# Gated delta-rule attention layer followed by a lookup-table-weight feed-forward block

A Trainium2 kernel in raw Bass, and a series of changes to it. Each change is traced through the code, then its result is given.

The kernel runs in two phases, an attention phase over NU = 64 units w (16 key heads times 4 batches) and a feed-forward phase, with barriers between them. In the attention phase each engine has its own program, returned as a start and a loop, and the programs run at different offsets in w so that one unit's loads overlap another's matmuls and vector work. Buffers such as m.X, m.AT, m.GB and m.TAB exist twice and are picked by w % 2; decay tables, triangular blocks and decoded weights pass through internal DRAM tensors. Apart from the barriers and each engine's own program order, order comes from semaphores: producers add to named counts, and the wrapper class Engine emits a wait only when the value asked for exceeds what that engine has already waited for. The feed-forward phase reuses some counts and finishes most of the reciprocal square roots of its normalisations on GpSimd.

## The inputs

The reference program's inputs, by name, type and shape:

~~~text
L0_attn_x: float32 [4, 1024, 256]
L0_attn_W_qkv: float32 [8192, 256]
L0_attn_W_z: float32 [4096, 256]
L0_attn_W_b: float32 [32, 256]
L0_attn_W_a: float32 [32, 256]
L0_attn_W_out: float32 [256, 4096]
L0_attn_conv_w: float32 [8192, 4]
L0_attn_dt_bias: float32 [32]
L0_attn_A_log: float32 [32]
L0_attn_norm_w: float32 [128]
L0_ffn_lut: float32 [16]
L0_ffn_gate_idx: int32 [688, 256]
L0_ffn_up_idx: int32 [688, 256]
L0_ffn_down_idx: int32 [256, 688]
~~~

## The kernel

This version passes the check below. Parts that the changes do not touch are left out, as marked.

~~~python
from contextlib import ExitStack
import numpy as np
import concourse.bass as bass
from concourse import mybir
F32 = mybir.dt.float32
I32 = mybir.dt.int32
ALU = mybir.AluOpType
ACT = mybir.ActivationFunctionType
AXIS = mybir.AxisListType
NB, S, HID = 4, 1024, 256
T = NB * S
NT = T // 128
KH, VH, D = 16, 32, 128
CH = 8
NU = KH * NB
NQ = 4 * NU
INTER, LUT = 688, 16
FT = (INTER + 127) // 128
FM = 128 * (FT - 1)
FR = INTER - FM
HC = 2 * FM + 64 + FR
GUC = 2 * HC
WCOLS = GUC + FT * HID
WC = WCOLS // KH
GUK = -(-GUC // WC)
GUN = 2 * FT - 1
MAGIC = 1597463007.0
EG, NEG, EGLB, EGLS, ROWJ = range(5)
SUB = 62
class Engine:
    def __init__(self, eng):
        self.eng = eng
        self.met = {}
    def wait_ge(self, sem, n):
        key = str(sem)
        if n > self.met.get(key, 0):
            self.eng.wait_ge(sem, n)
            self.met[key] = n
class Bag:
    pass
def by(t, n):
    return t.rearrange("p (u t) -> p u t", u=n)
def flat(t):
    return t.rearrange("p u t -> p (u t)")
def split(t):
    return t.rearrange("p (c r) t -> p c r t", c=2)
def inside(w):
    return 0 <= w < NU
def tile_count(w, t):
    return 4 * w + t
EARLY = (("tpq", 0, 0), ("tpq", 0, 1), ("tpk", 0, 0), ("tpk", 0, 1), ("kq", 0, 0), ("kq", 0, 1), ("kq", 0, 2),
         ("kq", 0, 3), ("tpv", 0, 0), ("tpv", 0, 1), ("tpv", 0, 2), ("tpv", 0, 3), ("tpq", 1, 0), ("tpq", 1, 1),
         ("tpk", 1, 0), ("tpk", 1, 1), ("kq", 1, 0), ("kq", 1, 1), ("kq", 1, 2), ("kq", 1, 3))
TURN = (("tpv", 1, 0), ("tpv", 1, 1), ("tpv", 1, 2), ("tpv", 1, 3), ("tpq", 2, 0), ("tpq", 2, 1), ("tpk", 2, 0),
# ... lines 55 to 64 left out
STRIP = strip_counts()
def newton(q, sem, n, t, y, tmp):
    q.wait_ge(sem, n)
    q.eng.tensor_scalar(y.bitcast(I32), t.bitcast(I32), -0.5, MAGIC, ALU.mult, ALU.add).then_inc(sem, 1)
    for i in range(3):
        q.wait_ge(sem, n + 4 * i + 1)
        q.eng.tensor_tensor(tmp, y, y, ALU.mult).then_inc(sem, 1)
        q.wait_ge(sem, n + 4 * i + 2)
        q.eng.tensor_tensor(tmp, tmp, t, ALU.mult).then_inc(sem, 1)
        q.wait_ge(sem, n + 4 * i + 3)
        q.eng.tensor_scalar(tmp, tmp, -0.5, 1.5, ALU.mult, ALU.add).then_inc(sem, 1)
        q.wait_ge(sem, n + 4 * i + 4)
        q.eng.tensor_tensor(y, y, tmp, ALU.mult).then_inc(sem, 1)
def tab(p, kind, h=None):
    v = p.tabs[kind].rearrange("p (k t r) -> p t k r", k=KH, t=NT)
    return v if h is None else v[:, 16 * h:16 * h + 16]
def cols(ap):
    return ap.rearrange("p t (k r) -> p t k r", r=2)
def main_sp(nc, s, g, m, p, dr):
    sp, q = Engine(nc.sync), nc.sync
    def ldw(w, t):
        if not inside(w):
            return
        if w:
            sp.wait_ge(s["pj"], 2 * tile_count(w - 1, t) + 2)
        q.dma_start(m.W[:, :, t, :], dr.wqkv[w % KH, :, :, t, :]).then_inc(s["dw%d" % t], 16)
    def ldz(w):
        if not inside(w):
            return
        sp.wait_ge(s["tabw"], 80)
        sp.wait_ge(s["z"], 4 * (w - 1))
        sp.wait_ge(s["dwz"], 16 * w)
        q.dma_start(m.Wz[:, w % 2], dr.wz[w % KH]).then_inc(s["dwz"], 16)
    def ldo(w):
        if not inside(w):
            return
        sp.wait_ge(s["tabw"], 80)
        sp.wait_ge(s["op"], 4 * (w - 1))
        sp.wait_ge(s["dwo"], 16 * w)
        q.dma_start(m.Wo[:, w % 2], dr.wo[w % KH]).then_inc(s["dwo"], 16)
    def ldg(w):
        if not inside(w):
            return
        kh, b = w % KH, w // KH
        sp.wait_ge(s["g3a"], 16)
        if w > 1:
            sp.wait_ge(s["strip"], STRIP["kq", w - 2, 3] + 1)
        q.dma_start(m.GB[w % 2][:].rearrange("p r c t -> p r (c t)"),
                    dr.gcd[32 * b + 2 * kh:32 * b + 2 * kh + 2, :].unsqueeze(0).to_broadcast([128, 2, S])).then_inc(s["dg"], 16)
        if w:
            sp.wait_ge(s["tabw"], 80)
            sp.wait_ge(s["dec"], 4 * (w - 1))
            q.dma_start(m.AB[w % 2][:], dr.abd[kh, :, b * CH:(b + 1) * CH, :]).then_inc(s["dg"], 16)
    def ldt(w):
        if not inside(w):
            return
        b = w // KH
        sp.wait_ge(s["tabw"], 80)
        sp.wait_ge(s["S"], CH * (w - 1))
        sp.wait_ge(s["core"], CH * (w - 1))
        sp.wait_ge(s["EB"], w - 1)
        sp.wait_ge(s["dt"], 16 * w)
        q.dma_start(m.TAB[w % 2][:], dr.tabd[w % KH, :, :, b * CH:(b + 1) * CH, :]).then_inc(s["dt"], 16)
    def ldx(w):
        if not inside(w) or w % KH or w < 2 * KH:
            return
        b = w // KH
        sp.wait_ge(s["z"], 4 * KH * (b - 1))
        sp.wait_ge(s["dx"], 16 * (b - 2))
        q.dma_start(m.xnT[:, b % 2], dr.xnd[b]).then_inc(s["dx"], 16)
# ... lines 135 to 139 left out
            sp.wait_ge(s["oacc"], 4 * (w + 1))
            q.dma_start(dr.accd[b], m.OACC[:, b % 2]).then_inc(s["doa"], 16)
        if b == 2:
            sp.wait_ge(s["z"], 4 * (w + 1))
            sp.wait_ge(s["doa"], 16)
            q.dma_start(g.A[:, 0:CH], dr.accd[0]).then_inc(s["da0"], 16)
    def xo(w, h):
        if not inside(w):
            return
        sp.wait_ge(s["x"], 4 * w + 2 * h + 2)
        sp.wait_ge(s["dxl"], 32 * w)
        for i in range(4):
            q.dma_start(dr.xb[i, 8 * h:8 * h + 8].rearrange("u a b -> a u b"),
                        m.X[w % 2][32 * i:32 * i + 32, 8 * h:8 * h + 8, 32 * i:32 * i + 32]).then_inc(s["dxo"], 16)
    def ui(w):
        if not inside(w):
            return
        sp.wait_ge(s["sub"], SUB * w)
        sp.wait_ge(s["duo"], 32 * w)
        q.dma_start(m.UL[:], dr.c_u0).then_inc(s["dui"], 16)
    def xl(w):
        if not inside(w):
            return
        sp.wait_ge(s["sub"], SUB * w)
        sp.wait_ge(s["tabw"], 80)
        sp.wait_ge(s["dxo"], 128 * (w + 1))
        for h in range(2):
            q.dma_start(m.XL[64 * h:64 * h + 64], dr.xb.rearrange("i u a b -> (i u) a b")).then_inc(s["dxl"], 16)
    def uo(w):
        if not inside(w):
            return
        sp.wait_ge(s["sub"], SUB * (w + 1))
        sp.wait_ge(s["dn"], 64 * w)
        for h in range(2):
            q.dma_start(dr.ub[:, :, h], m.UL[64 * h:64 * h + 64]).then_inc(s["duo"], 16)
    def nl(w):
        if not inside(w):
            return
        sp.wait_ge(s["duo"], 32 * (w + 1))
        sp.wait_ge(s["vn"], CH * (w - 1))
        for i in range(4):
            q.dma_start(m.N1[w % 2][32 * i:32 * i + 32, :, 32 * i:32 * i + 32],
                        dr.ub[16 * i:16 * i + 16].rearrange("u m h j -> (m h) u j")).then_inc(s["dn"], 16)
    def index(w):
        if not inside(w) or w % 4:
            return
        r = w // 4
        sp.wait_ge(s["lm"], LUT * r)
        q.dma_start(m.ix[:], dr.widx[r]).then_inc(s["dix"], 16)
    def decoded(w):
        if not inside(w) or w % 4 != 3:
            return
        r = w // 4
        sp.wait_ge(s["la"], 15 * (r + 1))
        q.dma_start(dr.wtd[r], m.wd[:]).then_inc(s["dwd"], 16)
    def start():
        q.dma_start(p.X[0], dr.x.rearrange("(n p) h -> p n h", p=128)[:, 0:8, :]).then_inc(s["x0"], 16)
        q.dma_start(g.cf[:], dr.c_f32[:, 0:129]).then_inc(s["cf"], 16)
        ldw(0, 0)
        ldw(0, 1)
        q.dma_start(m.CW[:], dr.convw.rearrange("k p t j -> p k t j")).then_inc(s["cwl"], 16)
        for j in range(1, 4):
            q.dma_start(p.X[j], dr.x.rearrange("(n p) h -> p n h", p=128)[:, 8 * j:8 * j + 8, :]).then_inc(s[f"x{j}"], 16)
        q.dma_start(p.wb, dr.wba).then_inc(s["wb"], 16)
        ldw(0, 2)
        ldw(0, 3)
        q.dma_start(p.hd[:, 0:1], dr.dtb).then_inc(s["hd"], 16)
        q.dma_start(p.hd[:, 1:2], dr.alog).then_inc(s["al"], 16)
        q.dma_start(p.reset, dr.c_reset).then_inc(s["reset"], 16)
        q.dma_start(p.last127, dr.c_f32[:, 129:257]).then_inc(s["l127"], 16)
        q.dma_start(g.mask, dr.c_mask).then_inc(s["cb"], 16)
        q.dma_start(m.nw[:], dr.normw).then_inc(s["nwl"], 16)
        q.dma_start(m.lc[:], dr.lut.to_broadcast([128, LUT])).then_inc(s["lcl"], 16)
        for b in range(2, NB):
            sp.wait_ge(s["xt0"], 4 * b + 4)
            q.dma_start(dr.xnd[b], p.xnT[b]).then_inc(s["xnw"], 16)
        sp.wait_ge(s["gst"], 5)
        q.dma_start(dr.gcd, p.ra).then_inc(s["g3a"], 16)
        ldg(0)
        for sem, n in (("cb", 16), ("lcl", 16), ("nws", 1), ("xnw", 32)):
            sp.wait_ge(s[sem], n)
    def loop():
        ldx(0)
        ldx(1)
        index(0)
        ldw(1, 1)
        ui(0)
        xo(0, 0)
        xo(0, 1)
        xl(0)
        ldg(1)
        ldw(1, 2)
        ldw(1, 3)
        ldx(2)
        ldw(1, 0)
        index(1)
        ldz(0)
        ldt(0)
        decoded(0)
        uo(0)
        ldw(2, 1)
        nl(0)
        ldg(2)
        ui(1)
        xo(1, 0)
        xo(1, 1)
        xl(1)
        ldw(2, 2)
        ldw(2, 3)
        ldx(3)
        ldo(0)
        ldw(2, 0)
        for u in range(NU + 2):
            index(u + 2)
            ldz(u + 1)
            ldt(u + 1)
            decoded(u + 1)
            ldg(u + 3)
            uo(u + 1)
            ldw(u + 3, 1)
            sto(u - 2)
            nl(u + 1)
            ui(u + 2)
            xo(u + 2, 0)
            xo(u + 2, 1)
            xl(u + 2)
            ldw(u + 3, 2)
            ldw(u + 3, 3)
            ldx(u + 4)
            ldo(u + 1)
            ldw(u + 3, 0)
        sp.wait_ge(s["dwd"], 16 * KH)
        sp.wait_ge(s["doa"], 32)
    return start, loop
def main_pe(nc, s, g, m, p, bk):
# ... lines 275 to 348 left out
    def low(w, u):
        bank = (bk.mr, bk.ml)[u // CH]
        return t.matmul(bank[64:128, u % CH * 64:(u % CH + 1) * 64], m.X[w % 2][0:64, u, 64:128], m.VL[0:64, u, :],
                        start=True, stop=True)
    def up(w, u):
        bank = (bk.mr, bk.ml)[u // CH]
        return t.matmul(bank[0:64, u % CH * 64:(u % CH + 1) * 64], m.Y2[64:128, u % CH, :], m.N1[w % 2][64:128, u, 64:128],
                        start=True, stop=True)
# ... lines 357 to 373 left out
    def m4(w):
        if not inside(w):
            return
        pe.wait_ge(s["y2"], 2 * w + 2)
        for u in range(CH, 2 * CH):
            ins = up(w, u)
        ins.then_inc(s["m4"], 1)
# ... lines 381 to 410 left out
    def sup(w, c):
        if not inside(w):
            return
        k = CH * w + c
        pe.wait_ge(s["VS"], k + 1)
        t.matmul(bk.kv[:, 0:256], m.K[w % 3][:, c, :], m.VS[:].rearrange("p r d -> p (r d)"),
                 start=True, stop=True).then_inc(s["sup"], 1)
# ... lines 418 to 447 left out
    def op(w, q):
        if not inside(w):
            return
        n = 4 * w + q
        pe.wait_ge(s["NT"], n + 1)
        pe.wait_ge(s["dwo"], 16 * (w + 1))
        for c in range(2):
# ... lines 455 to 458 left out
    def start():
# ... lines 460 to 477 left out
        pe.wait_ge(s["wb"], 16)
        pe.wait_ge(s["xt0"], NT // 2)
        rows = (bk.ml, bk.mr, bk.kv, bk.qa)
        for part in range(2):
# ... lines 482 to 491 left out
        for h in range(2):
            tpk(0, h)
    def tables():
        banks = (bk.out, bk.ml, bk.mr, bk.kv)
        for k, (row, ready) in enumerate(((p.ra, "gst"), (p.rb, "bst"))):
# ... lines 497 to 619 left out
def main_dve(nc, s, g, m, p, bk):
    dv, v = Engine(nc.vector), nc.vector
    def cvk(w, t, d):
        if not inside(w):
            return
        i = tile_count(w, t)
        if d == 1:
            dv.wait_ge(s["cv0"], i + 1)
        else:
            dv.wait_ge(s["cvk"], 3 * i + d - 1)
        v.scalar_tensor_tensor(m.CV[:, t, d:S], bk.pp[:, 0:S - d], m.CW[:, w % KH, t, 3 - d:4 - d], m.CV[:, t, d:S],
                               ALU.mult, ALU.add).then_inc(s["cvk"], 1)
# ... lines 632 to 651 left out
    def x(w, q):
        if not inside(w):
            return
        n = 4 * w + q
        kk = bk.strip[:].rearrange("p (c w t) -> p c w t", c=2, w=2)[:, :, 1, :]
        dv.wait_ge(s["kq"], n + 1)
        dv.wait_ge(s["m3"], 2 * (w - 2) + q // 2 + 1)
        dv.wait_ge(s["kss"], 5 * w + 4)
        dv.wait_ge(s["dec"], n + 1)
        for c in range(2):
            ins = v.scalar_tensor_tensor(m.X[w % 2][:, 4 * q + 2 * c:4 * q + 2 * c + 2, :], kk[:, c].unsqueeze(1).to_broadcast([128, 2, 128]),
                                         m.RHO[w % 2][:, 2 * q + c:2 * q + c + 1], m.GB[w % 2][:, :, 2 * q + c, :],
                                         ALU.mult, ALU.mult)
        ins.then_inc(s["x"], 1)
    def gmd(w, r):
        if not inside(w):
            return
        dv.wait_ge(s["dg"], 16 + 32 * w)
        v.tensor_tensor(m.GB[w % 2][:, r], m.GB[w % 2][:, r], g.mask.unsqueeze(1).to_broadcast([128, CH, 128]),
                        ALU.add).then_inc(s["gmd"], 1)
    def att(w, q):
        if not inside(w):
            return
        n = 4 * w + q
        qk = bk.strip[:].rearrange("p (c w t) -> p c w t", c=2, w=2)[:, :, 0, :]
        dv.wait_ge(s["at"], CH * (w - 2) + 2 * q + 2)
        dv.wait_ge(s["dec"], n + 1)
        dv.wait_ge(s["kss"], 5 * w + 4)
        for c in range(2):
            ins = v.scalar_tensor_tensor(m.AT[w % 2][:, 4 * q + 2 * c:4 * q + 2 * c + 2, :], qk[:, c].unsqueeze(1).to_broadcast([128, 2, 128]),
                                         m.RHO[w % 2][:, 2 * q + c:2 * q + c + 1], m.GB[w % 2][:, :, 2 * q + c, :],
                                         ALU.mult, ALU.mult)
        ins.then_inc(s["strip"], 1)
# ... lines 685 to 693 left out
    def y1r(w):
        if not inside(w):
            return
        dv.wait_ge(s["m1"], 2 * w + 2)
        dv.wait_ge(s["m2"], 2 * w)
        v.tensor_scalar(m.Y1[96:128], by(bk.mr[96:128, :], 16), -1.0, None, ALU.mult).then_inc(s["y1r"], 1)
    def v10(w):
        if not inside(w):
            return
        dv.wait_ge(s["u12"], 2 * w + 1)
        v.transpose(m.VL[32:64, :, 0:32], m.N1[w % 2][0:32, :, 32:64]).then_inc(s["v10"], 1)
    def ulr(w, h):
        if not inside(w):
            return
        dv.wait_ge(s["m4"], 2 * w + h + 1)
        v.tensor_copy(m.N1[w % 2][0:64, 8 * h:8 * h + 8, 64:128], by((bk.mr, bk.ml)[h][0:64, :], 8)).then_inc(s["ulr"], 1)
# ... lines 710 to 773 left out
    def oacc(w, q):
# ... lines 775 to 782 left out
        else:
            dv.wait_ge(s["oacc"], n - 3)
            v.tensor_tensor(o, o, by(bk.out[:], 2), ALU.add).then_inc(s["oacc"], 1)
    def lm(w, q):
        if not inside(w):
            return
        k = 4 * w + q
        r, i = k // LUT, k % LUT
        dv.wait_ge(s["ixf"], r + 1)
        if i == 0:
            dv.wait_ge(s["dwd"], 16 * r)
        dv.wait_ge(s["la"], 15 * r + max(0, i - 1))
        v.tensor_scalar((m.wv if i else m.wd)[:], m.ix[:].bitcast(F32), float(i), m.lc[:, i:i + 1], ALU.is_equal,
                        ALU.mult).then_inc(s["lm"], 1)
    def start():
        def stats(j, n0, n1):
# ... lines 799 to 804 left out
            dv.wait_ge(s["mv"], n1)
            v.tensor_scalar(p.var[:, n0:n1], p.mv[:, n0:n1, 1], 1e-5, None, ALU.add).then_inc(s["rsq"], 1)
            newton(dv, s["rsq"], 14 * j + 1, p.var[:, n0:n1], p.rstd[:, n0:n1], p.tn[:, n0:n1])
            dv.wait_ge(s["rsq"], 14 * j + 14)
# ... lines 809 to 840 left out
        dv.wait_ge(s["gst"], 5)
        dv.wait_ge(s["bst"], 2)
        v.tensor_tensor(p.rb, p.rb, p.ra, ALU.subtract).then_inc(s["bst"], 1)
    def tables():
        dv.wait_ge(s["col"], 4)
        v.tensor_copy(m.AB[0][:], p.BT[:, 0:CH, 0:2]).then_inc(s["ab"], 1)
        for r in range(2):
            gmd(0, r)
        v.tensor_copy(tab(p, ROWJ), cols(p.BT)).then_inc(s["dtab"], 1)
        for h, pb in enumerate((bk.qa, bk.out)):
            dv.wait_ge(s["glp"], h + 1)
            v.tensor_tensor(p.DL[:, 16 * h:16 * h + 16, :], pb[:].rearrange("p (t h) -> p t h", h=32),
                            p.BT[:, 16 * h:16 * h + 16, :], ALU.add).then_inc(s["dl"], 1)
        dv.wait_ge(s["egt"], 1)
        v.tensor_scalar(tab(p, NEG), tab(p, EG), -1.0, None, ALU.mult).then_inc(s["dtab"], 1)
    def loop():
        kred(0)
        tables()
        x(0, 0)
        att(0, 0)
        x(0, 1)
        att(0, 1)
        x(0, 2)
        att(0, 2)
        lm(0, 0)
        cvk(0, 2, 1)
        cvk(0, 2, 2)
        cvk(0, 2, 3)
        x(0, 3)
        lm(0, 1)
        att(0, 3)
        cvk(0, 3, 1)
        lm(0, 2)
        cvk(0, 3, 2)
        cvk(0, 3, 3)
        lm(0, 3)
        gmd(1, 0)
        gmd(1, 1)
        for u in range(NU + 2):
            state(u - 1, 0)
            core(u - 1, 0)
            r_(u - 1, 1)
            nrm(u - 2, 3)
            state(u - 1, 1)
            core(u - 1, 1)
            r_(u - 1, 2)
            cvk(u + 1, 0, 1)
            red(u - 1, 0)
            cvk(u + 1, 0, 2)
            oacc(u - 2, 3)
            state(u - 1, 2)
            core(u - 1, 2)
            seed(u - 1, 0)
            cvk(u + 1, 0, 3)
            r_(u - 1, 3)
# ... lines 896 to 907 left out
            core(u - 1, 4)
            lm(u + 1, 0)
            r_(u - 1, 5)
            kred(u + 1)
            x(u + 1, 0)
            att(u + 1, 0)
            state(u - 1, 5)
            core(u - 1, 5)
            nrm(u - 1, 1)
            r_(u - 1, 6)
            x(u + 1, 1)
            att(u + 1, 1)
            red(u - 1, 2)
            vt(u)
# ... lines 922 to 951 left out
def main_act(nc, s, g, m, p, bk):
# ... lines 953 to 975 left out
    def kt(w):
        if not inside(w):
            return
        ac.wait_ge(s["cvk"], 3 * tile_count(w, 1) + 3)
        ac.wait_ge(s["ks"], CH * (w - 2))
        a.activation(m.QK[:, 3 + w % 3, :], m.CV[:, 1, :], ACT.Silu).then_inc(s["kt"], 1)
    def qsq(w, h):
        if not inside(w):
            return
        ac.wait_ge(s["tpq"], 2 * w + h + 1)
        a.activation(m.CV[:, 0, 512 * h:512 * h + 512], bk.strip[:], ACT.Square).then_inc(s["strip"], 1)
    def kev(w, h):
        if not inside(w):
            return
        ac.wait_ge(s["tpk"], 2 * w + h + 1)
        ac.wait_ge(s["sup"], CH * (w - 2))
        a.activation(m.K[w % 3][:, 4 * h:4 * h + 4, :], by(bk.strip[:], 4), ACT.Silu).then_inc(s["strip"], 1)
    def ksq(w):
        if not inside(w):
            return
        ac.wait_ge(s["kt"], w + 1)
        ac.wait_ge(s["strip"], STRIP["tpk", w, 1] + 1)
        a.activation(by(m.CV[:, 1, :], CH), m.K[w % 3][:], ACT.Square).then_inc(s["ksq"], 1)
    def vev(w, r, h):
# ... lines 1000 to 1002 left out
        if w < 2:
            ac.wait_ge(s["tabw"], 80)
        ac.wait_ge(s["R"], CH * (w - 2) + 4 * h + 4)
        a.activation(m.V[w % 2][:, 4 * h:4 * h + 4, r, :], by(bk.strip[:], 4), ACT.Silu).then_inc(s["strip"], 1)
# ... lines 1007 to 1020 left out
    def y1l(w):
        if not inside(w):
            return
        ac.wait_ge(s["m1"], 2 * w + 2)
        ac.wait_ge(s["m2"], 2 * w)
        a.activation(m.Y1[32:64], by(bk.ml[32:64, :], 16), ACT.Copy, scale=-1.0).then_inc(s["y1l"], 1)
    def u12l(w):
        if not inside(w):
            return
        ac.wait_ge(s["m2"], 2 * w + 2)
        a.activation(m.N1[w % 2][0:32, :, 32:64], by(bk.ml[0:32, :], 16), ACT.Copy).then_inc(s["u12"], 1)
    def u12r(w):
        if not inside(w):
            return
        ac.wait_ge(s["m2"], 2 * w + 2)
        a.activation(m.N1[w % 2][64:96, :, 96:128], by(bk.mr[64:96, :], 16), ACT.Copy).then_inc(s["u12"], 1)
    def y2(w, h):
        if not inside(w):
            return
        ac.wait_ge(s["m3"], 2 * w + h + 1)
        ac.wait_ge(s["m4"], 2 * w + h)
        a.activation(m.Y2[64:128], by((bk.mr, bk.ml)[h][64:128, :], 8), ACT.Copy, scale=-1.0).then_inc(s["y2"], 1)
# ... lines 1043 to 1070 left out
    def sz(w, q):
        if not inside(w):
            return
        n = 4 * w + q
        ac.wait_ge(s["z"], n + 1)
        a.activation(bk.out[:], bk.out[:], ACT.Silu).then_inc(s["SZ"], 1)
# ... lines 1077 to 1083 left out
    def nt(w, q):
        if not inside(w):
            return
        n = 4 * w + q
        ac.wait_ge(s["ctp"], n + 1)
        ac.wait_ge(s["op"], n)
        a.activation(m.NTr[:], by(bk.out[:], 4), ACT.Copy, scale=m.nw[:, 0:1]).then_inc(s["NT"], 1)
    def start():
        banks = (bk.out, bk.ml, bk.mr, bk.kv)
        rows = (bk.ml, bk.mr, bk.kv, bk.qa)
        def xt(b):
            for j in range(4 * b, 4 * b + 4):
                ac.wait_ge(s["xtp"], j + 1)
                a.activation(p.xnT[b][:, :, 256 * (j % 4):256 * (j % 4) + 256], banks[j % 4][:].rearrange("p (h t) -> p h t", h=2),
                             ACT.Copy).then_inc(s["xt0"], 1)
# ... lines 1099 to 1125 left out
        ksq(0)
    def tables():
        banks = (bk.out, bk.ml, bk.mr, bk.kv)
        for k, col in enumerate((p.GC, p.BT)):
# ... lines 1130 to 1134 left out
        ac.wait_ge(s["col"], 2)
        a.activation(tab(p, EG), cols(p.GC), ACT.Exp).then_inc(s["egt"], 1)
        for h, pb in enumerate((bk.qa, bk.out)):
            ac.wait_ge(s["dl"], h + 1)
            a.activation(tab(p, EGLS, h), cols(pb[:].rearrange("p (t h) -> p t h", h=32)),
                         ACT.Exp).then_inc(s["egt"], 1)
        for i in range(4):
            dec(0, i)
        a.activation(tab(p, EGLB), cols(p.DL), ACT.Exp).then_inc(s["egt"], 1)
    def loop():
        tables()
# ... lines 1146 to 1211 left out
    return start, loop
def newton_pool(po, sem, n, t, y, tmp):
    for i in range(3):
        po.wait_ge(sem, n + 4 * i)
        po.eng.tensor_tensor(tmp, y, y, ALU.mult).then_inc(sem, 1)
        po.wait_ge(sem, n + 4 * i + 1)
        po.eng.tensor_tensor(tmp, tmp, t, ALU.mult).then_inc(sem, 1)
        po.wait_ge(sem, n + 4 * i + 2)
        po.eng.tensor_scalar(tmp, tmp, -0.5, 1.5, ALU.mult, ALU.add).then_inc(sem, 1)
        po.wait_ge(sem, n + 4 * i + 3)
        po.eng.tensor_tensor(y, y, tmp, ALU.mult).then_inc(sem, 1)
def main_pool(nc, s, g, m, p, dr):
    po, gp = Engine(nc.gpsimd), nc.gpsimd
    def sub(w, k):
# ... lines 1226 to 1231 left out
        gp.tensor_tensor(m.TM[:, 0:a, 0:b], m.UL[:, 0:a, k:k + 1].to_broadcast([128, a, b]),
                        m.XL[:, k, k + 1:32].unsqueeze(1).to_broadcast([128, a, b]), ALU.mult).then_inc(s["sub"], 1)
        po.wait_ge(s["sub"], i + 1)
        gp.tensor_tensor(m.UL[:, 0:a, k + 1:32], m.UL[:, 0:a, k + 1:32], m.TM[:, 0:a, 0:b], ALU.subtract).then_inc(s["sub"], 1)
    def nk(w):
        if not inside(w):
# ... lines 1238 to 1240 left out
        po.wait_ge(s["nk"], 13 * w + 12)
        gp.tensor_tensor(m.RK[w % 2][:], m.RK[w % 2][:], m.SS[:, CH:2 * CH], ALU.mult).then_inc(s["nk"], 1)
    def ng(w):
        if not inside(w):
# ... lines 1245 to 1247 left out
        po.wait_ge(s["VS"], CH * (w - 1))
        gp.tensor_tensor(m.EB[w % 2][:], m.TAB[w % 2][:, EGLB, :, :], m.RHO[w % 2][:].unsqueeze(2).to_broadcast([128, CH, 2]),
                        ALU.mult).then_inc(s["EB"], 1)
    def gm(w, r):
        if not inside(w):
            return
        po.wait_ge(s["dg"], 16 + 32 * w)
        gp.tensor_tensor(m.GB[w % 2][:, r], m.GB[w % 2][:, r], g.mask.unsqueeze(1).to_broadcast([128, CH, 128]),
                        ALU.add).then_inc(s["gm"], 1)
    def vsc(w, h):
# ... lines 1258 to 1261 left out
        po.wait_ge(s["strip"], max(STRIP["tpv", w, h], STRIP["tpv", w, 2 + h]) + 1)
        gp.tensor_tensor(rows, rows, m.RK[w % 2][:, 4 * h:4 * h + 4].unsqueeze(2).to_broadcast([128, 4, 256]),
                        ALU.mult).then_inc(s["VP"], 1)
    def tv(w, q):
# ... lines 1266 to 1269 left out
        po.wait_ge(s["on"], 12 * n)
        gp.tensor_tensor(by(m.tv[:], 2), by(m.SC[n % 2][:], 2),
                        m.EQ[w % 4][:, 2 * q:2 * q + 2].unsqueeze(2).to_broadcast([128, 2, 2]), ALU.add).then_inc(s["tv"], 1)
    def on(w, q):
        if not inside(w):
            return
        n = 4 * w + q
        po.wait_ge(s["oy"], n + 1)
        newton_pool(po, s["on"], 12 * n, m.tv[:], m.ty[:], m.tt[:])
    def ixf(w):
        if not inside(w) or w % 4:
            return
        po.wait_ge(s["dix"], 16 * (w // 4 + 1))
        gp.tensor_copy(m.ix[:].bitcast(F32), m.ix[:]).then_inc(s["ixf"], 1)
    def la(w, q):
        if not inside(w):
            return
        k = 4 * w + q
        r, i = k // LUT, k % LUT
        if i:
            po.wait_ge(s["la"], 15 * r + i - 1)
            po.wait_ge(s["lm"], k + 1)
            gp.tensor_tensor(m.wd[:], m.wd[:], m.wv[:], ALU.add).then_inc(s["la"], 1)
    def start():
        po.wait_ge(s["xtp"], NT // 2)
        gp.memset(m.N1[0][:], 0.0)
        gp.memset(m.N1[1][:], 0.0)
    def tables():
        po.wait_ge(s["egt"], 4)
        po.wait_ge(s["dtab"], 2)
        for k in range(4):
            gp.dma_start(dr.tabd[:, :, k].rearrange("k p t r -> p k (t r)"),
                        p.tabs[k].rearrange("p (k x) -> p k x", k=KH)).then_inc(s["tabw"], 16)
        gp.dma_start(dr.abd.rearrange("k p t r -> p k (t r)"),
                    p.tabs[ROWJ].rearrange("p (k x) -> p k x", k=KH)).then_inc(s["tabw"], 16)
    def loop():
        nk(0)
        tables()
        ixf(0)
        la(0, 0)
        la(0, 1)
        la(0, 2)
        sub(0, 0)
        sub(0, 1)
        sub(0, 2)
        sub(0, 3)
        sub(0, 4)
        sub(0, 5)
        sub(0, 6)
        sub(0, 7)
        sub(0, 8)
        sub(0, 9)
        sub(0, 10)
        sub(0, 11)
        sub(0, 12)
        sub(0, 13)
        la(0, 3)
        ng(0)
        sub(0, 14)
        sub(0, 15)
        ixf(1)
        sub(0, 16)
# ... lines 1332 to 1405 left out
def ffn_dve(nc, s, g, f, bk):
    dv, v = Engine(nc.vector), nc.vector
    def stats(i, j, src):
# ... lines 1409 to 1414 left out
        dv.wait_ge(s[f"nm{i}"], 4 * j + 4)
        v.tensor_scalar(f.var[:, i, js], f.mv[:, i, js, 1], 1e-5, None, ALU.add).then_inc(s[f"nv{i}"], 1)
        dv.wait_ge(s[f"nv{i}"], 2 * j + 1)
        v.tensor_scalar(f.rstd[:, i, js].bitcast(I32), f.var[:, i, js].bitcast(I32), -0.5, MAGIC, ALU.mult,
                        ALU.add).then_inc(s[f"nv{i}"], 1)
    def out(i, j, src, fin):
        dv.wait_ge(s[f"np{i}"], 12 * j + 12)
        for n in range(4 * j, 4 * j + 4):
            v.tensor_scalar(fin[:, n, :], src[:, n, :], f.mv[:, i, n, 0:1], f.rstd[:, i, n:n + 1],
                            ALU.subtract, ALU.mult).then_inc(s[f"nx{i}"], 1)
    def s1(j):
        if j < 4:
            dv.wait_ge(s["da%d" % (j // 2)], 16)
        stats(0, j, f.A)
    def o1(j):
        js = slice(4 * j, 4 * j + 4)
        out(0, j, f.A, f.A)
        dv.wait_ge(s["nx0"], 4 * j + 4)
        dv.wait_ge(s[f"x{j // 2}"], 32)
        v.tensor_tensor(f.A[:, js, :], f.A[:, js, :], f.xs[:, js, :], ALU.add).then_inc(s["x1f"], 1)
    def s2(j):
        dv.wait_ge(s["x1f"], j + 1)
        stats(1, j, f.A)
    def o2(j):
        out(1, j, f.A, f.xs)
    def s3(b):
        dv.wait_ge(s["fo"], 2 * b + 2)
        stats(2, b, f.F)
    def o3(b):
        js = slice(4 * b, 4 * b + 4)
        out(2, b, f.F, f.F)
        dv.wait_ge(s["nx2"], 4 * b + 4)
        v.tensor_tensor(f.F[:, js, :], f.F[:, js, :], f.A[:, js, :], ALU.add).then_inc(s["o"], 1)
    def gate(b, t):
        i = b * FT + t
# ... lines 1450 to 1459 left out
    def last(k):
# ... lines 1461 to 1468 left out
        dv.wait_ge(s["nm2"], n0 + 2)
        v.tensor_scalar(f.var[:, 2, js], f.mv[:, 2, js, 1], 1e-5, None, ALU.add).then_inc(s["nl"], 1)
        newton(dv, s["nl"], 14 * k + 1, f.var[:, 2, js], f.rstd[:, 2, js], f.tn[:, js])
        dv.wait_ge(s["nl"], 14 * k + 14)
        for n in range(n0, n0 + 2):
            v.tensor_scalar(f.F[:, n, :], f.F[:, n, :], f.mv[:, 2, n, 0:1], f.rstd[:, 2, n:n + 1],
                            ALU.subtract, ALU.mult).then_inc(s["nx2"], 1)
        dv.wait_ge(s["nx2"], n0 + 2)
        v.tensor_tensor(f.F[:, js, :], f.F[:, js, :], f.A[:, js, :], ALU.add).then_inc(s["o"], 1)
    s1(0)
    s1(1)
# ... lines 1480 to 1488 left out
            s1(b + 2)
        gate(b, 1)
        if b >= 2:
            s3(b - 2)
        gate(b, 2)
        if b < 6:
            o1(b + 2)
            s2(b + 2)
        gate(b, 3)
        if b >= 2:
            o3(b - 2)
        gate(b, 4)
        if b < 6:
            o2(b + 2)
        gate(b, 5)
    s3(6)
    o3(6)
    last(0)
    last(1)
def ffn_pool(nc, s, f):
    po, gp = Engine(nc.gpsimd), nc.gpsimd
    def root(i, j):
        js = slice(4 * j, 4 * j + 4)
        po.wait_ge(s[f"nv{i}"], 2 * j + 2)
        newton_pool(po, s[f"np{i}"], 12 * j, f.var[:, i, js], f.rstd[:, i, js], f.tp[:, i, js])
    for hb in f.hb:
        gp.memset(hb[:, FT - 1, :], 0.0).then_inc(s["hz"], 1)
    root(0, 0)
    root(0, 1)
    root(1, 0)
    root(1, 1)
    for b in range(8):
        if b < 6:
            root(0, b + 2)
        if b >= 2:
            root(2, b - 2)
        if b < 6:
            root(1, b + 2)
    root(2, 6)
def ffn_pe(nc, s, g, f, bk):
    pe = Engine(nc.tensor)
    def transposes(j):
        for i in (2 * j, 2 * j + 1):
            pb = bk.all[i % 2]
            pe.wait_ge(s["nx1"], 2 * i + 2)
            pe.wait_ge(s["xt0"], NT // 2 + i - 1)
            for k in range(2):
                for h in range(2):
                    ins = nc.tensor.transpose(pb[:, (2 * h + k) * 128:(2 * h + k + 1) * 128],
                                              f.xs[:, 2 * i + k, h * 128:(h + 1) * 128], g.ident)
            ins.then_inc(s["xtp"], 1)
    def gate_up(b, t):
        i = b * FT + t
        pe.wait_ge(s["ws"], 16)
        pe.wait_ge(s["xt0"], NT // 2 + 2 * b + 2)
        pe.wait_ge(s["h"], i - 1)
        if t == FT - 1:
# ... lines 1546 to 1578 left out
def ffn_act(nc, s, g, f, bk):
    ac, a = Engine(nc.scalar), nc.scalar
    def xt(j):
        for i in (2 * j, 2 * j + 1):
            ac.wait_ge(s["xtp"], NT // 2 + i + 1)
            a.activation(f.xnT[:, :, i * 256:(i + 1) * 256], bk.all[i % 2][:].rearrange("p (h t) -> p h t", h=2),
                         ACT.Copy).then_inc(s["xt0"], 1)
# ... lines 1586 to 1593 left out
    def fo(b, k):
        ac.wait_ge(s["dp"], 4 * b + 2 * k + 2)
        a.activation(f.F[:, 4 * b + 2 * k:4 * b + 2 * k + 2, :], bk.all[6 + k][:].rearrange("p (c n) -> p c n", c=2),
                     ACT.Copy).then_inc(s["fo"], 1)
# ... lines 1598 to 1613 left out
    def xs(j):
        nc.sync.dma_start(f.xs[:, 8 * j:8 * j + 8, :],
                          dr.x.rearrange("(n p) h -> p n h", p=128)[:, 8 * j:8 * j + 8, :]).then_inc(s[f"x{j}"], 16)
    def ws(sem, k0, k1):
        nc.sync.dma_start(f.ws[:].rearrange("p (k c) -> p k c", k=KH)[:, k0:k1],
                          dr.wtd[k0:k1].rearrange("k p c -> p k c")).then_inc(s[sem], 16)
# ... lines 1620 to 1631 left out
SEMS = ("cf", "x0", "x1", "x2", "x3", "cb", "wb", "l127", "hd", "al", "reset", "xnw", "g3a", "tabw",
# ... lines 1633 to 1641 left out
def program(nc, x, wqkv, wz, wo, convw, wba, dtb, alog, normw, lut, widx,
            c_f32, c_mask, c_reset, c_u0, out):
    with ExitStack() as ctx:
        s = {k: ctx.enter_context(nc.semaphore("s_" + k)) for k in SEMS}
# ... lines 1646 to 1649 left out
        dr.tabd = nc.dram_tensor("tabd", (KH, 128, 4, NT, 2), F32, kind="Internal").ap()
        dr.abd = nc.dram_tensor("abd", (KH, 128, NT, 2), F32, kind="Internal").ap()
        dr.gcd = nc.dram_tensor("gcd", (128, S), F32, kind="Internal").ap()
        dr.wtd = nc.dram_tensor("wtd", (KH, 128, WC), F32, kind="Internal").ap()
        dr.xnd = nc.dram_tensor("xnd", (NB, 128, 2, S), F32, kind="Internal").ap()
        dr.accd = nc.dram_tensor("accd", (NB, 128, CH, HID), F32, kind="Internal").ap()
        dr.xb = nc.dram_tensor("xb", (4, 16, 32, 32), F32, kind="Internal").ap()
        dr.ub = nc.dram_tensor("ub", (64, 16, 2, 32), F32, kind="Internal").ap()
        def alloc(stack, name, shape, dt=F32):
            return stack.enter_context(nc.sbuf_tensor(name, shape, dt))
        bk = Bag()
        bk.pp = ctx.enter_context(nc.psum_tensor("pp", [128, 1024], F32))
        bk.strip, bk.out, bk.ml, bk.mr, bk.kv, bk.qa = (ctx.enter_context(nc.psum_tensor(k, [128, 512], F32))
# ... lines 1663 to 1671 left out
        with ExitStack() as lp:
# ... lines 1673 to 1676 left out
            m.Wz = alloc(lp, "Wz", [128, 2, 2, 256])
            m.Wo = alloc(lp, "Wo", [128, 2, 2, HID])
            m.CW = alloc(lp, "CW", [128, KH, 4, 4])
            m.nw = alloc(lp, "nw", [128, 1])
# ... lines 1681 to 1688 left out
            m.N1 = [alloc(lp, f"N1{i}", [128, 2 * CH, 128]) for i in range(2)]
            m.XL = alloc(lp, "XL", [128, 32, 32])
            m.UL = alloc(lp, "UL", [128, 16, 32])
            m.TM = alloc(lp, "TM", [128, 16, 32])
# ... lines 1693 to 1700 left out
            m.R = [alloc(lp, f"R{i}", [128, 2, 128]) for i in range(2)]
            m.VN = alloc(lp, "VN", [128, 2, 128])
            m.VS = alloc(lp, "VS", [128, 2, 128])
            m.QE = alloc(lp, "QE", [128, 2, 128])
            m.CO = alloc(lp, "CO", [128, 2, 4, 128])
            m.JS = alloc(lp, "JS", [128, 4, 128])
            m.NTr = alloc(lp, "NTr", [128, 4, 128])
            m.TAB = [alloc(lp, f"TAB{i}", [128, 4, CH, 2]) for i in range(2)]
            m.SS = alloc(lp, "SS", [128, 2 * CH])
            m.RK, m.RHO = ([alloc(lp, f"{k}{i}", [128, CH]) for i in range(2)] for k in ("RK", "RHO"))
            m.EB = [alloc(lp, f"EB{i}", [128, CH, 2]) for i in range(2)]
            m.tk = alloc(lp, "tk", [128, CH])
            m.EQ = [alloc(lp, f"EQ{i}", [128, CH]) for i in range(4)]
            m.SC = [alloc(lp, f"SC{i}", [128, 4]) for i in range(2)]
            m.tv = alloc(lp, "tv", [128, 4])
            m.ty = alloc(lp, "ty", [128, 4])
            m.tt = alloc(lp, "tt", [128, 4])
            p = Bag()
            p.X = [t[:].rearrange("p (n a) d -> p n (a d)", a=2) for t in m.AT + m.N1]
            p.xnT = [m.xnT[:, 0], m.xnT[:, 1]] + [m.OACC[:, i].rearrange("p (h c) d -> p h (c d)", h=2) for i in range(2)]
            p.ra, p.rb, p.rc, p.rd = (m.QK[:, i, :] for i in (1, 2, 4, 5))
            p.GC, p.BT = (m.K[i][:].rearrange("p c (t h) -> p (c t) h", h=32) for i in (1, 2))
            p.DL = m.CO[:].rearrange("p n u (t h) -> p (n u t) h", h=32)
            v0 = m.V[0][:].rearrange("p c r d -> p (c r d)")
            p.tabs = [m.XL[:].rearrange("p a b -> p (a b)"), m.Wz[:].rearrange("p i h n -> p (i h n)"),
                      m.Wo[:].rearrange("p i h n -> p (i h n)"), v0[:, 0:S],
                      m.V[1][:].rearrange("p c r d -> p (c r d)")[:, 0:S]]
            p.last127 = m.JS[:, 0, :]
            p.reset = v0[:, S:2 * S]
            p.st = m.QE[:].rearrange("p r d -> p (r d)")[:, 0:6 * NT].rearrange("p (n k) -> p n k", k=6)
            w = m.NTr[:].rearrange("p u d -> p (u d)")
            p.mv = w[:, 0:2 * NT].rearrange("p (n k) -> p n k", k=2)
            p.var, p.rstd, p.tn, p.hd = (w[:, 128 + 32 * i:160 + 32 * i] for i in range(4))
            p.wb = m.VN[:, 0, :].rearrange("p (h k n) -> p h k n", h=2, k=2)
            parts = (main_sp(nc, s, g, m, p, dr), main_pe(nc, s, g, m, p, bk), main_dve(nc, s, g, m, p, bk),
                     main_act(nc, s, g, m, p, bk), main_pool(nc, s, g, m, p, dr))
            for start, loop in parts:
                start()
            nc.all_engine_barrier()
            for start, loop in parts:
                loop()
            nc.all_engine_barrier()
        with ExitStack() as tmp:
            f = Bag()
            f.A = g.A
            f.xnT = alloc(tmp, "fxnT", [128, 2, T])
            f.xs = alloc(tmp, "xs", [128, NT, HID])
            f.F = alloc(tmp, "F", [128, NT, HID])
            f.st = alloc(tmp, "st2", [128, 3, NT, 6])
            f.mv = alloc(tmp, "mv2", [128, 3, NT, 2])
            f.var = alloc(tmp, "var2", [128, 3, NT])
            f.rstd = alloc(tmp, "rstd2", [128, 3, NT])
            f.tn = alloc(tmp, "tn2", [128, NT])
            f.tp = alloc(tmp, "tp2", [128, 3, NT])
            f.ws = alloc(tmp, "ws", [128, WCOLS])
            f.hb = [alloc(tmp, f"hb{i}", [128, FT, 512]) for i in range(2)]
            f.sg = [alloc(tmp, f"sg{i}", [128, 512]) for i in range(2)]
            f.gu = f.ws[:, 0:GUC].rearrange("p (h n) -> p h n", h=2)
            f.dn = f.ws[:, GUC:].rearrange("p (t n) -> p t n", t=FT)
            ffn_sp(nc, s, f, dr)
            ffn_dve(nc, s, g, f, bk)
            ffn_pe(nc, s, g, f, bk)
            ffn_act(nc, s, g, f, bk)
            ffn_pool(nc, s, f)
            nc.all_engine_barrier()
def consts():
    i = np.arange(128)
    j, q = i[:, None], i[None, :]
    f = np.zeros((128, 257), np.float32)
    f[:, 0:128] = np.eye(128)
    f[127, 129:257] = 1.0
    f[:, 128] = 1.0
    mask = np.where(j > q, -1e30, 0.0).astype(np.float32)
    u0 = np.zeros((2, 64, 16, 32), np.float32)
    for h in range(2):
        u0[h, :, np.arange(16), 2 * np.arange(16) + h] = 1.0
    reset = np.ones((128, S), np.float32)
    reset[:, ::128] = 0.0
    return f, mask, reset, u0.reshape(128, 16, 32)
def kernel(**inputs):
    import concourse.bacc as bacc
    from concourse.bass_utils import run_bass_kernel_spmd
    a = {k: np.asarray(v) for k, v in inputs.items()}
    wq = a["L0_attn_W_qkv"]
    q = wq[0:KH * D].reshape(KH, 1, D, 2, 128)
    k = wq[KH * D:2 * KH * D].reshape(KH, 1, D, 2, 128)
    v = wq[2 * KH * D:].reshape(KH, 2, D, 2, 128)
    w = np.concatenate([q, k, v], 1).transpose(0, 4, 3, 1, 2)
    cw = a["L0_attn_conv_w"]
    c = np.concatenate([cw[0:KH * D].reshape(KH, 1, D, 4), cw[KH * D:2 * KH * D].reshape(KH, 1, D, 4),
                        cw[2 * KH * D:].reshape(KH, 2, D, 4)], 1).transpose(0, 2, 1, 3)
    z = a["L0_attn_W_z"].reshape(KH, 2 * D, 2, 128).transpose(0, 3, 2, 1)
    o = a["L0_attn_W_out"].reshape(HID, KH, 2, D).transpose(1, 3, 2, 0)
    ba = np.stack([a["L0_attn_W_b"], a["L0_attn_W_a"]]).reshape(2, 32, 2, 128).transpose(3, 2, 0, 1)
    gi, ui = (a[n].reshape(INTER, 2, 128).transpose(2, 1, 0) for n in ("L0_ffn_gate_idx", "L0_ffn_up_idx"))
    gu = np.zeros((128, 2, HC), gi.dtype)
    gu[:, :, 0:FM], gu[:, :, FM:2 * FM] = gi[:, :, 0:FM], ui[:, :, 0:FM]
    gu[:, :, 2 * FM:2 * FM + FR], gu[:, :, 2 * FM + 64:HC] = gi[:, :, FM:], ui[:, :, FM:]
    di = a["L0_ffn_down_idx"].T
    dt = np.zeros((FT * 128, HID), di.dtype)
    dt[0:FM], dt[FM + 64:FM + 64 + FR] = di[0:FM], di[FM:]
    dt = dt.reshape(FT, 128, HID).transpose(1, 0, 2).reshape(128, FT * HID)
    wi = np.concatenate([gu.reshape(128, GUC), dt], 1).reshape(128, KH, WC).transpose(1, 0, 2)
    cf, mask, reset, u0 = consts()
    arrays = {
# ... lines 1806 to 1811 left out
        "dtb": np.tile(a["L0_attn_dt_bias"], NB).reshape(128, 1),
        "alog": np.tile(a["L0_attn_A_log"], NB).reshape(128, 1),
# ... lines 1814 to 1820 left out
    for name, arr in arrays.items():
        arr = np.ascontiguousarray(arr)
        ins[name] = arr
        args.append(nc.dram_tensor(name, arr.shape, mybir.dt.from_np(arr.dtype), kind="ExternalInput").ap())
    out = nc.dram_tensor("y", (T, HID), F32, kind="ExternalOutput").ap()
# ... lines 1826 to 1829 left out
~~~

## The check

Each version is built for the chip and then run in the instruction-level simulator with its race detector on. The run must end, and the outputs must be finite and agree with the reference within bounds. A version can fail by a data race (a PSUM bank conflict among them), a semaphore race, a deadlock, NaN or inf, wrong values, a read of memory that it has not written, or a refusal by the build. The simulator fills memory that was never written with NaN and refuses most reads of bytes that still belong to an earlier tile.

## Change 1, to the kernel above

This one passes the check and is taken as given; a later change starts from it.

~~~diff
--- before.py
+++ after.py
@@ -218,6 +218,9 @@
         ldg(0)
         for sem, n in (("cb", 16), ("lcl", 16), ("nws", 1), ("xnw", 32)):
             sp.wait_ge(s[sem], n)
+    def table(k):
+        q.dma_start(dr.tabd[:, :, k].rearrange("k p t r -> p k (t r)"),
+                    p.tabs[k].rearrange("p (k x) -> p k x", k=KH)).then_inc(s["tabw"], 16)
     def loop():
         ldx(0)
         ldx(1)
~~~

## Change 2, to the kernel above

~~~diff
--- before.py
+++ after.py
@@ -1510,7 +1510,7 @@
     def root(i, j):
         js = slice(4 * j, 4 * j + 4)
         po.wait_ge(s[f"nv{i}"], 2 * j + 2)
-        newton_pool(po, s[f"np{i}"], 12 * j, f.var[:, i, js], f.rstd[:, i, js], f.tp[:, i, js])
+        newton_pool(po, s[f"np{i}"], 12 * j, f.var[:, i, js], f.rstd[:, i, js], f.tp[:])
     for hb in f.hb:
         gp.memset(hb[:, FT - 1, :], 0.0).then_inc(s["hz"], 1)
     root(0, 0)
@@ -1751,7 +1751,7 @@
             f.var = alloc(tmp, "var2", [128, 3, NT])
             f.rstd = alloc(tmp, "rstd2", [128, 3, NT])
             f.tn = alloc(tmp, "tn2", [128, NT])
-            f.tp = alloc(tmp, "tp2", [128, 3, NT])
+            f.tp = alloc(tmp, "tp2", [128, 4])
             f.ws = alloc(tmp, "ws", [128, WCOLS])
             f.hb = [alloc(tmp, f"hb{i}", [128, FT, 512]) for i in range(2)]
             f.sg = [alloc(tmp, f"sg{i}", [128, 512]) for i in range(2)]
~~~

The change shrinks f.tp to one four-column scratch tile, which every call of root in ffn_pool now shares. Two things are to be checked: whether f.tp[:] matches the shape of the f.var and f.rstd slices in newton_pool, and whether the first write of f.tp in each root is ordered after the last read of it in the preceding root, whichever s["np{i}"] that one counts on.

In `root`, `js` spans four columns, so `f.var[:, i, js]` and `f.rstd[:, i, js]` are 128 by 4. The new `f.tp[:]` is 128 by 4 as well, and the shapes agree.

`newton_pool` adds 12 to `s[f"np{i}"]`. `root(0, 1)` waits for `np0` at 12 before its first multiply, so it follows all of `root(0, 0)`. Its last instruction, `po.eng.tensor_tensor(y, y, tmp, ALU.mult)`, reads `f.tp` and raises `np0` to 24. Next comes `root(1, 0)`, whose first multiply writes `f.tp`. It waits for `nv1` at 2; its wait on `np1` is for 0 and is not emitted. `nv1` comes from `stats(1, 0)` in `s2(0)`, which needs `x1f` at 1 from `o1(0)`, and that asks for `np0` at 12 only. With `s2(0)` right after `o1(0)`, as the printed loop pairs them, no wait in this chain asks for 24, so the write of `f.tp` races with the preceding read.

By the Trainium skill's GPSIMD page a Q7 core finishes its share of one instruction before starting the next, and each partition stays with one core. A chip should thus be unharmed; the check's ordering rule is broken.

Verdict: it fails with a data race.

Result: the version failed with a data race.

~~~text
RaceCondition: Single-core race (core 0)
WRITE(tp2) without proper synchronization with prior op READ(tp2) which is Pool instruction #8738, but this WRITE is only synchronized with Pool instructions through #8737.
Prior Instruction I-71803 :  PL TensorTensor wait:S[s_np0]>=23 out=[dt.float32@rstd2_set+4:[[96, 128], [1, 4]]] in=[dt.float32@rstd2_set+4:[[96, 128], [1, 4]], dt.float32@tp2_set:[[4, 128], [1, 4]]] op=AluOpType.mult  update:S[s_np0]++1
Current Instruction I-71805 :  PL TensorTensor wait:S[s_nv1]>=2 out=[dt.float32@tp2_set:[[4, 128], [1, 4]]] in=[dt.float32@rstd2_set+32:[[96, 128], [1, 4]], dt.float32@rstd2_set+32:[[96, 128], [1, 4]]] op=AluOpType.mult  update:S[s_np1]++1
~~~

## Change 3, to the kernel above

~~~diff
--- before.py
+++ after.py
@@ -866,9 +866,8 @@
         cvk(0, 2, 1)
         cvk(0, 2, 2)
         cvk(0, 2, 3)
-        x(0, 3)
+        lm(0, 0)
         lm(0, 1)
-        att(0, 3)
         cvk(0, 3, 1)
         lm(0, 2)
         cvk(0, 3, 2)
~~~

The change puts an lm(0, 0) below the cvk(0, 2, d) calls in main_dve and takes x(0, 3) and att(0, 3) out of that place. Two things are to be checked: whether lm(0, 0) still precedes every la that needs m.wd, and whether s["x"], s["strip"] and the last quarter of m.X[0] and m.AT[0] are complete when xo and the later readers wait for them.

The diff touches only lines below the `cvk(0, 2, d)` calls, so the `lm(0, 0)` after `att(0, 2)` stays. The Vector queue now holds `lm(0, 0)`, three `cvk` calls, `lm(0, 0)` again, then `lm(0, 1)`. Each `lm` call adds 1 to `s["lm"]`; those with `i` equal to 0 write `m.wd`, the others `m.wv`.

The second `lm(0, 0)` already makes the count 2. `la(0, 1)` has `k` equal to 1 and waits with `po.wait_ge(s["lm"], k + 1)`, which is 2, and then reads `m.wv`. That tile is written by `lm(0, 1)`, which brings the count to 3. The GpSimd read is released one instruction early and races with the write of `m.wv`.

`x(0, 3)` and `att(0, 3)` are now issued nowhere, so `s["x"]` stops at 3. `xo(0, 1)` waits for 4, `ldg(1)` stands behind it, and `gmd(1, 0)` waits for `dg` at 48 ahead of `x(1, 0)`: a deadlock too. `lm(0, 1)` and `la(0, 1)` precede that ring and need nothing from it, so the race comes first.

Verdict: it fails with a data race.

Result: the version failed with a data race.

~~~text
RaceCondition: Single-core race (core 0)
READ(wv) without proper synchronization with prior op WRITE(wv) which is DVE instruction #171, but this READ is only synchronized with DVE instructions through #170.
Prior Instruction I-26038 : DVE TensorScalarPtr out=[dt.float32@wv_set:[[270, 128], [1, 270]]] in=[dt.float32@ix_set:[[270, 128], [1, 270]], 1, dt.float32@lc_set+1:[[16, 128], [1, 1]]] op0=AluOpType.is_equal reverse0=False op1=AluOpType.mult reverse1=False apply_transpose=False is_tensor_scalar_addr=False is_scalar_tensor_tensor=False is_tensor_tensor_scan=False negate_second_output=False  update:S[s_lm]++1
Current Instruction I-52234 :  PL TensorTensor wait:S[s_lm]>=2 out=[dt.float32@wd_set:[[270, 128], [1, 270]]] in=[dt.float32@wd_set:[[270, 128], [1, 270]], dt.float32@wv_set:[[270, 128], [1, 270]]] op=AluOpType.add  update:S[s_la]++1
~~~

## Change 4, on top of change 1

~~~diff
--- before.py
+++ after.py
@@ -161,7 +161,6 @@
         if not inside(w):
             return
         sp.wait_ge(s["sub"], SUB * w)
-        sp.wait_ge(s["tabw"], 80)
         sp.wait_ge(s["dxo"], 128 * (w + 1))
         for h in range(2):
             q.dma_start(m.XL[64 * h:64 * h + 64], dr.xb.rearrange("i u a b -> (i u) a b")).then_inc(s["dxl"], 16)
@@ -227,11 +226,22 @@
         index(0)
         ldw(1, 1)
         ui(0)
+        sp.wait_ge(s["egt"], 1)
+        table(EG)
+        sp.wait_ge(s["dtab"], 1)
+        q.dma_start(dr.abd.rearrange("k p t r -> p k (t r)"),
+                    p.tabs[ROWJ].rearrange("p (k x) -> p k x", k=KH)).then_inc(s["tabw"], 16)
+        sp.wait_ge(s["dtab"], 2)
+        table(NEG)
+        sp.wait_ge(s["egt"], 3)
+        table(EGLS)
+        ldw(1, 2)
         xo(0, 0)
+        sp.wait_ge(s["egt"], 4)
+        table(EGLB)
         xo(0, 1)
         xl(0)
         ldg(1)
-        ldw(1, 2)
         ldw(1, 3)
         ldx(2)
         ldw(1, 0)
@@ -865,13 +875,13 @@
         att(0, 1)
         x(0, 2)
         att(0, 2)
-        lm(0, 0)
+        x(0, 3)
+        att(0, 3)
         cvk(0, 2, 1)
         cvk(0, 2, 2)
         cvk(0, 2, 3)
-        x(0, 3)
+        lm(0, 0)
         lm(0, 1)
-        att(0, 3)
         cvk(0, 3, 1)
         lm(0, 2)
         cvk(0, 3, 2)
@@ -1725,9 +1735,9 @@
             p.GC, p.BT = (m.K[i][:].rearrange("p c (t h) -> p (c t) h", h=32) for i in (1, 2))
             p.DL = m.CO[:].rearrange("p n u (t h) -> p (n u t) h", h=32)
             v0 = m.V[0][:].rearrange("p c r d -> p (c r d)")
-            p.tabs = [m.XL[:].rearrange("p a b -> p (a b)"), m.Wz[:].rearrange("p i h n -> p (i h n)"),
-                      m.Wo[:].rearrange("p i h n -> p (i h n)"), v0[:, 0:S],
-                      m.V[1][:].rearrange("p c r d -> p (c r d)")[:, 0:S]]
+            v1 = m.V[1][:].rearrange("p c r d -> p (c r d)")
+            p.tabs = [v1[:, S:2 * S], m.Wz[:].rearrange("p i h n -> p (i h n)"),
+                      m.Wo[:].rearrange("p i h n -> p (i h n)"), v0[:, 0:S], v1[:, 0:S]]
             p.last127 = m.JS[:, 0, :]
             p.reset = v0[:, S:2 * S]
             p.st = m.QE[:].rearrange("p r d -> p (r d)")[:, 0:6 * NT].rearrange("p (n k) -> p n k", k=6)
~~~

The change issues the table copies from main_sp, moves the EG table from m.XL to m.V[1], drops the s["tabw"] wait in xl, and reorders early calls in main_sp and main_dve. Two things are to be checked: whether v1[:, S:2 * S] is free from the EG write until its last read, and whether s["tabw"] at 80 shows every table copy in main_sp and main_pool landed.

The EG activation writes `v1[:, S:2 * S]` and raises `egt` to 1. VectorE reads it for NEG, raising `dtab` to 2, and `table(EG)` reads it after `egt` is 1. The printed overwriter is `vev` for unit 1, which waits for `tabw` at 80. The half is free only while 80 means that every copy is done.

`main_sp` now issues five copies: EG, ROWJ, NEG, EGLS and EGLB, 80 counts. `main_pool` still calls `tables()` after `nk(0)`, which issues the same five, so the total is 160. Its waits are `egt` at 4 and `dtab` at 2; neither depends on a copy, and `tables()` holds no `tabw` wait before its first DMA. That DMA writes `dr.tabd[:, :, 0]`, the bytes `table(EG)` writes from the sync queue. The Trainium skill's DMA page says that only a waited completion semaphore orders two DMAs, so the two writes race.

Both carry equal values, but the doubled count can harm a chip as well: `tabw` can reach 80 with one table copied twice and EGLB not yet landed, which releases `ldt(0)` and `vev` early.

Verdict: it fails with a data race.

Result: the version failed with a data race.

~~~text
RaceCondition: Single-core race (core 0)
WRITE(tabd) without proper synchronization with prior op WRITE(tabd) that updates s_tabw to 16, but this WRITE only waited on s_tabw >= 0. Both are SDMA packets (numbered per (queue, engine) ring, over the whole run, in the order their producers registered them): prior is packets on HWDGE queue of SP (qSPDynamicHW) engines 0,1,2,3,4,5,6,7,8,9,10,11,12,13,14,15 (#25 on engine 0); current is packets on SWDGE queue 0 (qPoolDynamic) engines 0,1,2,3,4,5,6,7,8,9,10,11,12,13,14,15 (#0 on engine 0): different DMA queues, and nothing but a waited semaphore orders packets across queues. Remedy: wait the [cut]
[cut]
~~~
